# Latent and grouped-query cross-attention layers, then a mixture-of-experts feed-forward

A Trainium2 kernel in raw Bass, and a series of changes to it. Each change is traced through the code, then its result is given.

For each of four batches the kernel runs a first attention layer of 16 heads (four blocks of four units) and a second layer of 8 key/value blocks with four query units each, then all batches go through 16 routed experts and one further expert. SP loads inputs and weights, the pool engine (GpSimd) splits weights into high and low parts and takes inverse roots, and the tensor engine (PE) runs matmuls and transposes through the eight banks of `ps`. The scalar engine (ACT) computes exponentials, squares and high parts, and the vector engine (DVE) computes maxima, low parts and residual additions. The SBUF buffers are views of two arenas, several of them used as alternating halves. Counting semaphores that are never reset order everything; their thresholds are computed from the batch, block, unit and step, and some carry a starting count.

## The inputs

The reference program's inputs, by name, type and shape:

~~~text
x: float32 [4, 256, 512]
ctx_4096: float32 [4, 1601, 512]
mask_1x1xSxS2_ff0: float32 [1, 1, 256, 1601]
L0_xattn_Wq_d: float32 [512, 64]
L0_xattn_W_qk: float32 [64, 512]
L0_xattn_Wkv_d: float32 [512, 32]
L0_xattn_Wv_u: float32 [32, 512]
L0_ffn_gate_w: float32 [8, 512]
L0_ffn_base_w: float32 [512, 512]
L0_ffn_base_b: float32 [512]
L0_ffn_lora_A: float32 [8, 16, 512]
L0_ffn_lora_B: float32 [8, 512, 16]
L1_xattn_Wq: float32 [4096, 512]
L1_xattn_Wk: float32 [1024, 512]
L1_xattn_Wv: float32 [1024, 512]
L1_xattn_Wo: float32 [512, 4096]
L1_xattn_q_norm_w: float32 [128]
L1_xattn_k_norm_w: float32 [128]
L1_ffn_gate_w: float32 [16, 512]
L1_ffn_bias: float32 [16]
L1_ffn_Wg: float32 [16, 256, 512]
L1_ffn_Wu: float32 [16, 256, 512]
L1_ffn_Wd: float32 [16, 512, 256]
L1_ffn_Sg: float32 [256, 512]
L1_ffn_Su: float32 [256, 512]
L1_ffn_Sd: float32 [512, 256]
~~~

## The kernel

This version passes the check below. Parts that the changes do not touch are left out, as marked.

~~~python
from contextlib import ExitStack
import concourse.bass as bass
from concourse import mybir
F32 = mybir.dt.float32
F32R = mybir.dt.float32r
ALU = mybir.AluOpType
ACT = mybir.ActivationFunctionType
AX_X = mybir.AxisListType.X
P = 128
B, S, D = 4, 256, 512
NK = 1601
NKP = NK + 1
KT = D // P
QT = S // P
TT = -(-NK // P)
LAST = NK - (TT - 1) * P
STEPS = -(-TT // 2)
H0, LQ, LKV = 16, 64, 32
E0, R0 = 8, 16
KVH, GRP, HD = 8, 4, 128
E1, INNER, TOPK = 16, 256, 4
TOK = B * S // P
BLK0 = H0 // GRP
BLKS = BLK0 + KVH
UNITS = BLKS * GRP
EPS = 1e-5
NEG = -3.0e38
CHUNKS = [(0, 512), (512, 288), (800, 512), (1312, 290)]
HALVES = [(0, 800), (800, 801)]
AG = E0 * R0 + E0
def keys_in(t):
    return P if t < TT - 1 else LAST
def xattn_ffn_kernel(nc, x, ctx_t, mask, wqd, wqk, wdkv, wvu, ag_t, base_t, base_b, lora_b, wk, wv, wq, wo,
                     norms, gate_t, gate_bias, wg, wu, wd, out, x_mid):
    with ExitStack() as ctx:
        def sem(name):
            return ctx.enter_context(nc.semaphore(name))
        R_COLS, F_COLS = 35732, 17470
        arena_r = ctx.enter_context(nc.sbuf_tensor("arena_r", [P, R_COLS], F32R))
        arena_f = ctx.enter_context(nc.sbuf_tensor("arena_f", [P, F_COLS], F32))
        ps = ctx.enter_context(nc.psum_tensor("ps", [P, 8, 512], F32))
        top = {"r": 0, "f": 0}
        def take(which, *dims, at=None):
            n = 1
            for d in dims:
                n *= d
            arena = arena_r if which == "r" else arena_f
            if at is None:
                at = top[which]
                top[which] += n
            assert at + n <= (R_COLS if which == "r" else F_COLS), (which, at + n)
            v = arena[:, at:at + n]
            if len(dims) == 2:
                v = v.rearrange("p (a b) -> p a b", b=dims[1])
            if len(dims) == 3:
                v = v.rearrange("p (a b c) -> p a b c", b=dims[1], c=dims[2])
            return v
        def raw(v):
            return v.bitcast(F32)
# ... lines 60 to 121 left out
        def s_half(h, n):
            return ps[:, 2 * h:2 * h + 2, :].rearrange("p a b -> p (a b)")[:, 0:n]
        def strided(view, off, *dims):
            a = view[:, off:off + 1]
            return bass.AP(tensor=a.tensor, offset=a.offset, ap=[list(a.ap[0])] + [list(d) for d in dims])
        def step_cols(k):
            return (P, slice(0, 512)) if k < STEPS - 1 else (LAST, slice(0, S))
        LOW, RES, TRN = (0, 1), (2, 3), (6, 7)
        SCORE_STEPS = {0: (0, 0), 1: (0, 1), 3: (1, 0), 4: (1, 1)}
        EXP_STEPS = {2: 0, 5: 1}
        OUT_STEPS = {2: 0, 5: 1}
        Q_AT, K_LAG = 2, 4
        T, Y, U = (4, 5), 6, 7
# ... lines 135 to 192 left out
        pe_y = sem("pe_y")
        dve_y = sem("dve_y")
        pe_low = sem("pe_low")
        pe_res = sem("pe_res")
# ... lines 197 to 213 left out
        act_xg = sem("act_xg")
        dve_xlo = sem("dve_xlo")
        pe_lg = sem("pe_lg")
        act_lg = sem("act_lg")
        dve_cw = sem("dve_cw")
        pe_gu = sem("pe_gu")
        act_sil = sem("act_sil")
        dve_z = sem("dve_z")
        act_z = sem("act_z")
        dve_zl = sem("dve_zl")
        pe_dn = sem("pe_dn")
        dve_dn = sem("dve_dn")
        S0, PT0, PP0, AV0, U0_, Z0, DN0 = 2, 2, STEPS, 2, 2, 2, 4
        LN_PER_B = 3
        SPLIT0, SPLITB = 5, 6
        xnT_all = [take("r", KT, TOK * P, at=i * KT * TOK * P) for i in range(2)]
        er_at = 2 * KT * TOK * P
        E_R = 2 * KT * INNER + 2 * D
        ew = [[take("r", E_R, at=er_at + (2 * b + i) * E_R) for i in range(2)] for b in range(2)]
        z_hl = [take("r", 2, TOK * P, at=er_at + 4 * E_R + i * 2 * TOK * P) for i in range(2)]
        def gu_w(buf, part, which):
            return ew[buf][part][:, which * KT * INNER:(which + 1) * KT * INNER].rearrange(
                "p (k i) -> p k i", i=INNER)
        def dn_w(buf, part):
            return ew[buf][part][:, 2 * KT * INNER:].rearrange("p (k n) -> p k n", n=D)
# ... lines 239 to 250 left out
        rank = take("f", TOK, E1, at=m_at + 2400)
        wsum = take("f", TOK, at=m_at + 2528)
        cmp1 = [take("f", TOK * E1 * E1, at=m_at), take("f", TOK * E1 * E1, at=m_at + 2540)]
        assert m_at + 2540 + TOK * E1 * E1 <= const_at
        CONSTS = 11
        def wait_alone(eng, *waits):
            for s_, value in waits:
                eng.wait_ge(s_, value)
            eng.sem_inc(alone[eng.engine], 1)
        block = ctx.enter_context(nc.Block())
        @block.sync
        def _(sp):
            for dst, src in ((mask_sb, mask.rearrange("t p k -> p t k")), (wqd_sb, wqd), (wvu_sb, wvu),
                             (norm_w, norms)):
                sp.dma_start(dst, src).then_inc(dma_const, 16)
            def load(n, slot, dst, src):
                sp.wait_ge(pool_split, n - 1)
                sp.dma_start(dst, src).then_inc(dma_raw[slot], 16)
            def kv_part(slot):
                return raw_w[:, slot, 0:KT * HD].rearrange("p (k d) -> p k d", d=HD)
            sp.dma_start(kv_part(0), wdkv).then_inc(dma_raw[0], 16)
            sp.dma_start(kv_part(1), wk[0]).then_inc(dma_raw[1], 16)
            load(2, 0, kv_part(0), wv[0])
            load(3, 1, raw_w[:, 1, :], wq[0, 0])
            load(4, 0, raw_w[:, 0, :], wq[0, 1])
            with sp.Fori(0, B) as b:
                sp.wait_ge(pe_pT, b * (UNITS * STEPS) + PP0)
                for k in range(KT):
                    sp.dma_start(ctx_raw[k], ctx_t[b, k]).then_inc(dma_ctx[k], 16)
                sp.wait_ge(dma_x_out, b * 16)
                sp.dma_start(xb, x[b].rearrange("t p d -> p t d")).then_inc(dma_x, 16)
                with sp.Fori(0, BLK0) as k:
                    sp.wait_ge(pe_q0, b * BLK0 + k)
                    sp.dma_start(wqk_sb[0:LQ], wqk[k]).then_inc(dma_wqk, 16)
                sp.wait_ge(pe_pT, b * (UNITS * STEPS) + H0 * STEPS + PP0)
                for dst, src in ((base_sb, base_t), (ag_sb, ag_t), (lorab_sb, lora_b),
                                 (baseb_sb[0:1], base_b)):
                    sp.dma_start(dst, src).then_inc(dma_ffn, 16)
                with sp.Fori(0, KVH) as g:
                    n = b * (KVH * SPLITB) + g * SPLITB + SPLIT0
                    load(n, 1, raw_w[:, 1, :], wo[g, 0])
                    load(n + 1, 0, kv_part(0), wk[g + 1])
                    load(n + 2, 1, kv_part(1), wv[g + 1])
                    load(n + 3, 0, raw_w[:, 0, :], wo[g, 1])
                    load(n + 4, 1, raw_w[:, 1, :], wq[g + 1, 0])
                    load(n + 5, 0, raw_w[:, 0, :], wq[g + 1, 1])
                sp.wait_ge(dve_y, (b + 1) * (UNITS * QT))
                sp.dma_start(x_mid[b].rearrange("t p d -> p t d"), xb).then_inc(dma_x_out, 16)
            sp.wait_ge(dma_x_out, B * 16)
            sp.wait_ge(pe_y, B * UNITS * QT)
            sp.dma_start(x_all.rearrange("p (b t) d -> p b t d", t=QT),
                         x_mid.rearrange("b t p d -> p b t d")).then_inc(dma_xall, 16)
            sp.wait_ge(pool_split, B * KVH * SPLITB + SPLIT0)
            sp.dma_start(gate_sb, gate_t).then_inc(dma_gate, 16)
            sp.dma_start(bias_sb, gate_bias).then_inc(dma_gate, 16)
            base = B * KVH * SPLITB + SPLIT0
            def load_expert(e, slot):
                n = KT * INNER
                sp.dma_start(raw_e[slot][:, 0:n], wg[e]).then_inc(dma_raw[slot], 16)
                sp.dma_start(raw_e[slot][:, n:2 * n], wu[e]).then_inc(dma_raw[slot], 16)
                sp.dma_start(raw_e[slot][:, 2 * n:], wd[e]).then_inc(dma_raw[slot], 16)
# ... lines 312 to 318 left out
            load_expert(E1, 0)
            sp.wait_ge(dve_dn, (E1 + 1) * TOK + DN0)
            sp.dma_start(out.rearrange("b t p d -> p b t d"),
                         x_all.rearrange("p (b t) d -> p b t d", t=QT)).then_inc(dma_out, 16)
            sp.wait_ge(dma_out, 16)
        @block.gpsimd
        def _(pool):
            def step(ins):
                ins.then_inc(pool_const, 1)
# ... lines 328 to 342 left out
            def kv_raw(slot):
                return raw_w[:, slot, 0:KT * HD].rearrange("p (k d) -> p k d", d=HD)
            def q_raw(slot):
                return raw_w[:, slot, :].rearrange("p (k d) -> p k d", d=2 * HD)
            def split_chunk(slot, loads, dsts, src, hi_n):
                pool.wait_ge(dma_raw[slot], loads)
                wait_alone(pool)
                pool.tensor_copy(dsts[0], src).then_inc(pool_tmp, 1)
                pool.wait_ge(pool_tmp, hi_n)
                return pool.tensor_tensor(dsts[1], src, raw(dsts[0]), ALU.subtract)
            def pick(hl, *idx):
                return [hl[0][idx], hl[1][idx]]
# ... lines 355 to 360 left out
            TMP_BLK = 1 + TT + SPLITB + 2
            TMP_B = LN_PER_B + KVH * TMP_BLK
            def inverse_root(dst, src, mul, add, tmp_n):
                wait_alone(pool)
                n = dst.shape[-1]
                pool.tensor_scalar(mid[:, 0:n], src, mul, add, ALU.mult, ALU.add).then_inc(pool_tmp, 1)
                pool.wait_ge(pool_tmp, tmp_n)
                return pool.tensor_tensor(dst, mid[:, 0:n], half_exp[:, 0:n], ALU.pow)
            with pool.Fori(0, B) as b:
# ... lines 370 to 375 left out
                with pool.Fori(0, KVH) as g:
                    blk = b * KVH + g
                    t0 = b * TMP_B + g * TMP_BLK + (5 + LN_PER_B)
                    pool.wait_ge(act_qss, blk * (QT * GRP) + QT * GRP)
                    inverse_root(rq, qss, 1.0, HD * EPS, t0 + 1).then_inc(pool_rq, 1)
                    pool.wait_ge(pool_rq, blk + 1)
                    for t in range(TT):
                        n = keys_in(t)
                        wait_alone(pool, (act_kss, blk * TT + (t + 1)))
                        pool.tensor_scalar(mid[0:n, 0:1], ssq[0:n, t:t + 1], 1.0 / HD, EPS, ALU.mult,
                                           ALU.add).then_inc(pool_tmp, 1)
# ... lines 387 to 392 left out
                    def split_o(pair, slot, loads, m):
                        for i in range(2):
                            j = 2 * pair + i
                            head = b * UNITS + g * GRP + (H0 + j)
                            pool.wait_ge(pe_y, head * QT - QT)
                            ins = split_chunk(slot, loads, pick(wo_hl, every, i),
                                              raw_w[:, slot, i * D:(i + 1) * D], m + (i + 1))
                            ins.then_inc(pool_wo, 1)
                        return ins
                    split_o(0, 1, ld + 48, m)
                    pool.wait_ge(pool_wo, blk * GRP + 2)
                    pool.sem_inc(pool_split, 1)
                    pool.wait_ge(pe_kv, blk * TT + TT)
                    split_chunk(0, ld + 64, pick(wkv_hl, every, 0), kv_raw(0), m + 3).then_inc(pool_split, 1)
                    split_chunk(1, ld + 64, pick(wkv_hl, every, 1), kv_raw(1), m + 4).then_inc(pool_split, 1)
                    split_o(1, 0, ld + 80, m + 4)
                    pool.wait_ge(pool_wo, blk * GRP + 4)
                    pool.sem_inc(pool_split, 1)
                    split_chunk(1, ld + 80, pick(wq_hl, every, 0), q_raw(1), m + 7).then_inc(pool_split, 1)
                    split_chunk(0, ld + 96, pick(wq_hl, every, 1), q_raw(0), m + 8).then_inc(pool_split, 1)
            t1 = 5 + B * TMP_B
            pool.wait_ge(dve_var, B * LN_PER_B * QT + TOK)
            inverse_root(rstd, mv[:, :, 1], 1.0, EPS, t1 + 1).then_inc(pool_rstd, 1)
            pool.wait_ge(pe_y, B * UNITS * QT)
            def split_expert(e, slot, loads, tmp_n):
                pool.wait_ge(dma_raw[slot], loads)
                wait_alone(pool)
                pool.tensor_copy(ew[slot][0], raw_e[slot]).then_inc(pool_tmp, 1)
                pool.wait_ge(pool_tmp, tmp_n)
                pool.tensor_tensor(ew[slot][1], raw_e[slot], raw(ew[slot][0]),
                                   ALU.subtract).then_inc(pool_split, 1)
            had = [16 * (3 + 3 * B * KVH), 16 * (2 + 3 * B * KVH)]
            for e in range(2):
                split_expert(e, e, had[e] + 48, t1 + 2 + e)
# ... lines 427 to 430 left out
            pool.wait_ge(pe_dn, (E1 - 1) * TOK)
            split_expert(None, 0, had[0] + 48 * 9, t1 + 2 + E1)
        def unit_mm(pe, dst, left, right, parts, start, stop):
            for n, (a, c) in enumerate(parts):
                ins = pe.matmul(dst, left[a], right[c], start=start and n == 0,
                                stop=stop and n == len(parts) - 1)
            return ins
        THREE = ((0, 0), (0, 1), (1, 0))
        @block.tensor
        def _(pe):
            pe.sem_inc(pe_pT, PP0)
            pe.sem_inc(pe_av, AV0)
            pe.wait_ge(pool_const, CONSTS)
            pe.wait_ge(dma_const, 64)
            def transpose_x(ln):
                pe.wait_ge(dve_xn, ln * QT + QT)
                for k in range(KT):
                    for q in range(QT):
                        c = (k % 2) * S + q * P
                        ins = pe.transpose(ps[:, T[k // 2], c:c + P], nat[:, q, k * P:(k + 1) * P], ident)
                    if k % 2:
                        ins.then_inc(pe_xn, 1)
            def units(u0_, layer, b, blk_in_b):
                def scores(j, q, h):
                    u = u0_ + j
                    pe.wait_ge(dve_s, u * 4 + (2 * q + h + 1 - 2 + S0))
                    for i in range(2):
                        c0, n = CHUNKS[2 * h + i]
# ... lines 459 to 466 left out
                def transposes(j, k):
                    u = u0_ + j
                    if k == 0:
                        pe.wait_ge(act_p, u * QT + QT)
                    pe.wait_ge(dve_pT, u * STEPS + (k + 1 - 2 + PT0))
                    for i in range(min(2, TT - 2 * k)):
                        t = 2 * k + i
                        n = keys_in(t)
                        for q in range(QT):
                            c = i * S + q * P
                            ins = pe.transpose(ps[0:n, T[(j + k) % 2], c:c + P],
                                               probs[:, j % 2, q, t * P:t * P + n], ident)
                    ins.then_inc(pe_pT, 1)
                def values(j, k):
                    u = u0_ + j
                    pe.wait_ge(dve_pT, u * STEPS + (k + 1 + PT0))
                    if k == 0:
                        pe.wait_ge(dve_u, u + (1 - 2 + U0_))
                    dst = ps[:, U, (j % 2) * S:(j % 2 + 1) * S]
                    for i in range(min(2, TT - 2 * k)):
# ... lines 487 to 489 left out
                        first, last = t == 0, t == TT - 1
                        if layer == 0:
                            ins = unit_mm(pe, dst, [v0[0:n, t, :]] * 1, right, ((0, 0), (0, 1)), first, last)
                        else:
                            ins = unit_mm(pe, dst, [v[0:n, t, :] for v in v_hl], right, THREE, first, last)
                    ins.then_inc(pe_av, 1)
                def outputs(j, q):
                    u = u0_ + j
                    if q == 0:
                        pe.wait_ge(dve_u, u + (1 + U0_))
                        if layer == 1:
                            pe.wait_ge(pool_wo, (b * KVH + blk_in_b) * GRP + (j + 1))
                    pe.wait_ge(dve_y, u * QT + q)
                    qs = slice(q * P, (q + 1) * P)
                    if layer == 0:
                        ins = pe.matmul(ps[:, Y, 0:LKV], u0[:, j % 2, qs],
                                        wvu_sb[:, bass.ds(blk_in_b * (GRP * LKV) + j * LKV, LKV)], start=True, stop=True)
                    else:
                        ins = unit_mm(pe, ps[:, Y, :], [v[:, j % 2, qs] for v in uT_hl],
                                      [v[:, j % 2, :] for v in wo_hl], THREE, True, True)
                    ins.then_inc(pe_y, 1)
                for q in range(QT):
                    for h in range(2):
                        scores(0, q, h)
                for j in range(GRP):
                    transposes(j, 0)
                    for k in range(STEPS):
                        if k + 1 < STEPS:
                            transposes(j, k + 1)
                        if j + 1 < GRP and k in SCORE_STEPS:
# ... lines 520 to 525 left out
            with pe.Fori(0, B) as b:
# ... lines 527 to 551 left out
                with pe.Fori(0, BLK0) as k:
                    blk = b * BLK0 + k
                    u0_ = b * UNITS + k * GRP
                    pe.wait_ge(dma_wqk, blk * 16 + 16)
                    pe.wait_ge(dve_pT, u0_ * STEPS + PT0)
                    for j in range(GRP):
                        ins = pe.matmul(ps[:, T[j // 2], (j % 2) * S:(j % 2 + 1) * S], wqk_sb[0:LQ, j, :],
                                        cqT[0:LQ, :], start=True, stop=True)
                    ins.then_inc(pe_q0, 1)
                    pe.wait_ge(dve_q0, blk * 4 + 4)
                    units(u0_, 0, b, k)
                transpose_x(b * LN_PER_B + 1)
                pe.wait_ge(act_xnT, b * LN_PER_B * 2 + 4)
# ... lines 565 to 578 left out
                    pe.wait_ge(dve_lw, b * QT + (q + 1))
                    pe.transpose(ps[:, TRN[q], 0:P], lw[:, q, :], ident).then_inc(pe_lw, 1)
                for q in range(QT):
                    pe.wait_ge(act_lw, b * QT + (q + 1))
                    pe.matmul(ps[:, RES[q], :], lwT[:, q, :], lorab_sb, start=False,
                              stop=True).then_inc(pe_res, 1)
                transpose_x(b * LN_PER_B + 2)
                wait_alone(pe, (dve_xnT, b * 2 + 2))
                with pe.Fori(0, KVH) as g:
                    blk = b * KVH + g
                    u0_ = b * UNITS + g * GRP + H0
                    pe.wait_ge(pool_split, blk * SPLITB + SPLIT0)
                    pe.wait_ge(dve_y, u0_ * QT)
                    for q in range(QT):
                        for pair in range(2):
                            for k in range(KT):
                                ins = unit_mm(pe, ps[:, (Y, U)[q], pair * S:(pair + 1) * S],
                                              [v[:, k, q * P:(q + 1) * P] for v in xnT_hl],
                                              [v[:, pair, k, :] for v in wq_hl], THREE, k == 0,
                                              k == KT - 1)
                        ins.then_inc(pe_q, 1)
                    def kv_tile(t):
                        if t >= 4:
                            pe.wait_ge(dve_kn, blk * TT + (t - 3))
                            pe.wait_ge(dve_v, blk * TT + (t - 3))
                        n = keys_in(t)
                        dst = ps[0:n, t % 4, 0:2 * HD].rearrange("p (w d) -> p w d", d=HD)
                        for k in range(KT):
                            ins = unit_mm(pe, dst, [v[:, k, t * P:t * P + n] for v in ctx_hl],
                                          [v[:, :, k, :] for v in wkv_hl], THREE, k == 0, k == KT - 1)
                        ins.then_inc(pe_kv, 1)
                    def k_transpose(t):
                        pe.wait_ge(dve_kn, blk * TT + (t + 1))
                        c = t // 4
                        if t % 4 == 0:
                            if c < 2:
                                pe.wait_ge(dve_qT, blk * 2 + 2)
                            else:
                                pe.wait_ge(dve_kT, blk * 4 + (c - 1))
                        n = keys_in(t)
                        ins = pe.transpose(ps[:, T[c % 2], (t % 4) * P:(t % 4) * P + n],
                                           knat[0:n, t % 4, :], ident[0:n, 0:n])
                        ins.then_inc(pe_knat, 1)
                    for t in range(TT):
                        kv_tile(t)
                        if t == Q_AT:
                            pe.wait_ge(dve_qn, blk * QT + QT)
                            pe.wait_ge(dve_pT, u0_ * STEPS + PT0)
                            for j in range(GRP):
                                for q in range(QT):
# ... lines 629 to 659 left out
            def expert(e, buf):
                pe.wait_ge(pool_split, base + 1 + e)
                for c in range(2):
                    for it in range(2):
                        n = 2 * c + it
                        pe.wait_ge(dve_z, e * 4 + (n + 1 - 2 + Z0))
                        for which in range(2):
                            w = [gu_w(buf, part, which) for part in range(2)]
# ... lines 668 to 673 left out
                for t in range(TOK):
                    pe.wait_ge(dve_zl, e * 4 + ((2 if t < TOK // 2 else 4) + Z0))
                    pe.wait_ge(dve_dn, e * TOK + (t + 1 - 4 + DN0))
                    for it in range(2):
                        ins = unit_mm(pe, ps[:, 4 + t % 4, :], [v[:, it, t * P:(t + 1) * P] for v in z_hl],
# ... lines 679 to 686 left out
        def _(act):
            act.preload_act_table(ACT.Exp)
            def copy(dst, src, **kw):
                return act.activation(dst, src, ACT.Copy, **kw)
            def xnT_copies(ln, layer1):
                for i in range(2):
                    act.wait_ge(pe_xn, ln * 2 + (i + 1))
                    dst = (xnT_hl[0] if layer1 else xnT_f)[:, 2 * i:2 * i + 2, :]
                    copy(dst, ps[:, T[i], :].rearrange("p (k s) -> p k s", s=S)).then_inc(act_xnT, 1)
            def units(u0_, layer):
                def exps(j, q):
                    u = u0_ + j
                    act.wait_ge(dve_max, u * QT + (q + 1))
                    act.activation(probs[:, j % 2, q, 0:NK], probs[:, j % 2, q, 0:NK], ACT.Exp,
                                   bias=negmax[:, j % 2, q:q + 1],
                                   accum_out=rowsum[:, j % 2, q:q + 1]).then_inc(act_p, 1)
                def highs(j, k):
                    u = u0_ + j
                    act.wait_ge(pe_pT, u * STEPS + (k + 1 + PP0))
                    act.wait_ge(pe_av, u * STEPS + (k + 1 - 2 + AV0))
                    buf = (j + k) % 2
                    n, c = step_cols(k)
                    copy(pT_hl[0][0:n, buf, c], ps[0:n, T[buf], c]).then_inc(act_pT, 1)
                def head(j):
                    u = u0_ + j
                    act.wait_ge(pe_av, (u + 1) * STEPS + AV0)
                    src = ps[:, U, (j % 2) * S:(j % 2 + 1) * S]
                    dst = u0 if layer == 0 else uT_hl[0]
                    copy(dst[:, j % 2, :], src).then_inc(act_u, 1)
                for q in range(QT):
                    exps(0, q)
                for j in range(GRP):
                    for k in range(STEPS):
                        highs(j, k)
                        if j + 1 < GRP and k in EXP_STEPS:
                            exps(j + 1, EXP_STEPS[k])
                    head(j)
            with act.Fori(0, B) as b:
                for k in range(KT):
                    act.wait_ge(dma_ctx[k], b * 16 + 16)
                    if k == 0:
                        act.wait_ge(pe_kv, b * (KVH * TT))
                    copy(ctx_hl[0][:, k, 0:NK], ctx_raw[k]).then_inc(act_ctx, 1)
                for i in range(2):
                    act.wait_ge(pe_xn, b * (LN_PER_B * 2) + (i + 1))
                    act.wait_ge(dve_ctx, b * KT + KT)
                    copy(xnT_f[:, 2 * i:2 * i + 2, :],
                         ps[:, T[i], :].rearrange("p (k s) -> p k s", s=S)).then_inc(act_xnT, 1)
                for c, (c0, n) in enumerate(CHUNKS):
                    act.wait_ge(pe_k0, b * 4 + (c + 1))
                    n = min(n, NK - c0)
                    copy(k0[:, c0:c0 + n], ps[:, c, 0:n]).then_inc(act_k0, 1)
                for c in range(4):
                    act.wait_ge(pe_v0, b * 4 + (c + 1))
                    if c < 3:
                        copy(v0[:, 4 * c:4 * c + 4, :],
                             ps[:, T[c % 2], :].rearrange("p (t d) -> p t d", d=P)).then_inc(act_v0, 1)
                    else:
                        copy(v0[0:LAST, TT - 1, :], ps[0:LAST, T[c % 2], 0:P]).then_inc(act_v0, 1)
                with act.Fori(0, BLK0) as kk:
                    act.wait_ge(pe_q0, b * BLK0 + kk + 1)
                    for i in range(2):
                        copy(q0[:, 2 * i:2 * i + 2, :],
                             ps[:, T[i], :].rearrange("p (k s) -> p k s", s=S),
                             scale=float(LKV) ** -0.5).then_inc(act_q0, 1)
                    units(b * UNITS + kk * GRP, 0)
                xnT_copies(b * LN_PER_B + 1, False)
                act.wait_ge(dve_gate, b + 1)
                act.activation(g_e, g_a, ACT.Exp).then_inc(act_ge, 1)
                for q in range(QT):
                    act.wait_ge(pe_lw, b * QT + (q + 1))
                    copy(lwT[:, q, :], ps[:, TRN[q], 0:P]).then_inc(act_lw, 1)
                xnT_copies(b * LN_PER_B + 2, True)
                with act.Fori(0, KVH) as g:
                    blk = b * KVH + g
                    for q in range(QT):
                        act.wait_ge(pe_q, blk * QT + (q + 1))
                        for j in range(GRP):
                            n = q * GRP + j
                            act.wait_ge(act_qss, blk * (QT * GRP) + max(n - 1, 0))
                            act.activation(junk[:, n % 2, :], ps[:, (Y, U)[q], j * P:(j + 1) * P],
                                           ACT.Square, accum_out=qss[:, n:n + 1]).then_inc(act_qss, 1)
                    act.wait_ge(act_qss, blk * (QT * GRP) + QT * GRP)
                    def kv(t):
                        n = keys_in(t)
                        act.wait_ge(pe_kv, blk * TT + (t + 1))
                        act.wait_ge(act_kss, blk * TT + max(t - 1, 0))
                        act.activation(junk[0:n, t % 2, :], ps[0:n, t % 4, 0:P], ACT.Square,
                                       accum_out=ssq[0:n, t:t + 1]).then_inc(act_kss, 1)
                        copy(v_hl[0][0:n, t, :], ps[0:n, t % 4, P:2 * P]).then_inc(act_v, 1)
                    def kT(c):
                        act.wait_ge(pe_knat, blk * TT + min(4 * c + 4, TT))
                        n = min(512, NK - 512 * c)
                        copy(kT_hl[0][:, 512 * c:512 * c + n], ps[:, T[c % 2], 0:n],
                             scale=norm_w[:, 1:2]).then_inc(act_kT, 1)
                    for t in range(TT):
                        kv(t)
                        if t == Q_AT:
                            for i in range(2):
# ... lines 786 to 791 left out
                    for c in range(2, 4):
                        kT(c)
                    act.wait_ge(act_kss, blk * TT + TT)
                    units(b * UNITS + g * GRP + H0, 1)
            for t in range(TOK):
                act.wait_ge(pe_mx, t + 1)
# ... lines 798 to 805 left out
            act.preload_act_table(ACT.Silu)
            act.sem_inc(act_z, Z0)
            def expert(e):
                def silu(n):
                    act.wait_ge(pe_gu, e * 4 + (n + 1))
                    act.wait_ge(dve_z, e * 4 + (n + 1 - 2 + Z0))
                    act.activation(sil[:, n % 2, :], ps[:, 2 * (n % 2), :], ACT.Silu).then_inc(act_sil, 1)
                def high(n):
                    act.wait_ge(dve_z, e * 4 + (n + 1 + Z0))
                    c, it = n // 2, n % 2
                    copy(z_hl[0][:, it, c * 512:(c + 1) * 512], zf[:, n % 2, :]).then_inc(act_z, 1)
                silu(0)
                for n in range(1, 4):
                    silu(n)
                    high(n - 1)
                high(3)
            with act.Fori(0, E1 + 1) as e:
                expert(e)
        @block.vector
        def _(dve):
            dve.sem_inc(dve_s, S0)
            dve.sem_inc(dve_pT, PT0)
            dve.sem_inc(dve_u, U0_)
            dve.sem_inc(dve_z, Z0)
            dve.sem_inc(dve_zl, Z0)
            dve.wait_ge(pool_const, CONSTS)
            dve.wait_ge(dma_const, 64)
            dve.sem_inc(dve_dn, DN0)
            def low(dst, src, hi):
                return dve.tensor_tensor(dst, src, raw(hi), ALU.subtract)
            def layernorm(ln):
                for q in range(QT):
                    dve.bn_stats(stats[:, q, :], xb[:, q, :]).then_inc(dve_stat, 1)
                for q in range(QT):
                    wait_alone(dve, (dve_stat, ln * QT + (q + 1)))
                    dve.bn_aggr(mv[:, q, :], stats[:, q, :]).then_inc(dve_var, 1)
                dve.wait_ge(pool_rstd, ln + 1)
                for q in range(QT):
                    dve.tensor_scalar(nat[:, q, :], xb[:, q, :], mv[:, q, 0:1], rstd[:, q:q + 1],
                                      ALU.subtract, ALU.mult).then_inc(dve_xn, 1)
            def units(u0_, layer, kk):
                def maxima(j, q, h):
                    u = u0_ + j
                    n = u * 4 + (2 * q + h + 1)
                    dve.wait_ge(pe_s, n)
                    if q == 0 and h == 0:
                        dve.wait_ge(pe_pT, u * STEPS + (PP0 - STEPS))
                    p = j % 2
                    k0_, w = HALVES[h]
                    dst = probs[:, p, q, k0_:k0_ + w]
                    if h == 1:
                        dve.wait_ge(dve_s, n - 1 + S0)
                    wait_alone(dve)
                    first = NEG if h == 0 else mx_a[:, p, q:q + 1]
# ... lines 860 to 866 left out
                    if h == 1:
                        dve.wait_ge(dve_s, n + S0)
                        dve.tensor_scalar(negmax[:, p, q:q + 1], mx[:, p, q:q + 1], -1.0, None,
                                          ALU.mult).then_inc(dve_max, 1)
                def lows(j, k):
                    u = u0_ + j
                    buf = (j + k) % 2
                    n, c = step_cols(k)
                    dve.wait_ge(act_pT, u * STEPS + (k + 1))
                    low(pT_hl[1][0:n, buf, c], ps[0:n, T[buf], c],
                        pT_hl[0][0:n, buf, c]).then_inc(dve_pT, 1)
                def head(j):
                    u = u0_ + j
                    p = j % 2
                    dve.wait_ge(act_u, u + 1)
                    dve.reciprocal(rinv[:, p, :], rowsum[:, p, :]).then_inc(dve_rinv, 1)
                    if layer == 0:
                        dve.sem_inc(dve_u, 1)
                    else:
                        low(uT_hl[1][:, p, :], ps[:, U, p * S:(p + 1) * S],
                            uT_hl[0][:, p, :]).then_inc(dve_u, 1)
                def add_out(j, q):
                    u = u0_ + j
                    dve.wait_ge(pe_y, u * QT + (q + 1))
                    if q == 0:
                        dve.wait_ge(dve_rinv, u + 1)
                    if layer == 0:
                        cols = xb[:, q, bass.ds(kk * (GRP * LKV) + j * LKV, LKV)]
                        src = ps[:, Y, 0:LKV]
                    else:
                        cols, src = xb[:, q, :], ps[:, Y, :]
                    dve.scalar_tensor_tensor(out=cols, in0=src, scalar=rinv[:, j % 2, q:q + 1], in1=cols,
                                             op0=ALU.mult, op1=ALU.add).then_inc(dve_y, 1)
                for q in range(QT):
                    for h in range(2):
# ... lines 902 to 913 left out
            LINKS = 9
            def link(b, ins):
                link_n[0] += 1
                ins.then_inc(dve_link, 1)
                dve.wait_ge(dve_link, b * LINKS + link_n[0])
            def ranks(b, score, rank, work, n, e):
                rows, cols = (e, n), (e, n)
                per_j = strided(score, 0, (e, n), (0, e), (1, e))
                per_e = strided(score, 0, (e, n), (1, e), (0, e))
                before = strided(tri[:, 0, :], 0, (0, n), (E1, e), (1, e))
                gt, eq = [strided(w, 0, (e * e, n), (e, e), (1, e)) for w in work]
                dve.tensor_tensor(gt, per_j, per_e, ALU.is_gt).then_inc(dve_cmp, 1)
                link(b, dve.tensor_tensor(eq, per_j, per_e, ALU.is_equal))
                link(b, dve.tensor_tensor(eq, eq, before, ALU.mult))
                link(b, dve.tensor_tensor(gt, gt, eq, ALU.add))
                link(b, dve.tensor_reduce(rank, gt, AX_X, ALU.add))
            with dve.Fori(0, B) as b:
# ... lines 931 to 937 left out
                for c, (c0, n) in enumerate(CHUNKS):
# ... lines 939 to 941 left out
                    low(cols, ps[P // 2:, c, 0:n], cols).then_inc(dve_k0, 1)
                with dve.Fori(0, BLK0) as kk:
                    blk = b * BLK0 + kk
                    for i in range(2):
                        dve.wait_ge(act_q0, blk * 2 + (i + 1))
                        for row in (LKV, 3 * LKV):
                            cols = q0[row:row + LKV, 2 * i:2 * i + 2, :]
                            dve.scalar_tensor_tensor(
                                out=cols,
                                in0=ps[row:row + LKV, T[i], :].rearrange("p (k s) -> p k s", s=S),
                                scalar=float(LKV) ** -0.5, in1=raw(cols), op0=ALU.mult,
                                op1=ALU.subtract).then_inc(dve_q0, 1)
                    units(b * UNITS + kk * GRP, 0, kk)
                dve.wait_ge(dve_y, b * (UNITS * QT) + H0 * QT)
                layernorm(b * LN_PER_B + 1)
                link_n[0] = 0
                dve.wait_ge(pe_low, b * QT + QT)
                link(b, dve.tensor_copy(gate, ps[:, LOW[0]:LOW[0] + 2, E0 * R0:AG]))
                link(b, dve.tensor_reduce(g_m, gate, AX_X, ALU.max))
                dve.tensor_tensor(g_a, gate, strided(g_m, 0, (1, QT), (0, E0)),
                                  ALU.subtract).then_inc(dve_gate, 1)
                ranks(b, gate, g_rank, cmp0, QT, E0)
                dve.wait_ge(act_ge, b + 1)
                link(b, dve.scalar_tensor_tensor(out=g_a, in0=g_rank, scalar=2.0, in1=g_e, op0=ALU.is_lt,
                                                 op1=ALU.mult))
                link(b, dve.tensor_reduce(g_sum, g_a, AX_X, ALU.add))
# ... lines 968 to 995 left out
                    def v_low(t):
                        n = keys_in(t)
                        dve.wait_ge(act_v, blk * TT + (t + 1))
                        low(v_hl[1][0:n, t, :], ps[0:n, t % 4, P:2 * P],
                            v_hl[0][0:n, t, :]).then_inc(dve_v, 1)
                    def k_norm(t):
                        n = keys_in(t)
                        dve.wait_ge(pool_rk, blk * TT + (t + 1))
                        if t >= 4:
                            dve.wait_ge(pe_knat, blk * TT + (t - 3))
                        dve.tensor_scalar(knat[0:n, t % 4, :], ps[0:n, t % 4, 0:P], rk[0:n, t:t + 1], None,
                                          ALU.mult).then_inc(dve_kn, 1)
                    def kT(c):
                        dve.wait_ge(act_kT, blk * 4 + (c + 1))
                        n = min(512, NK - 512 * c)
                        cols = slice(512 * c, 512 * c + n)
                        dve.scalar_tensor_tensor(out=kT_hl[1][:, cols], in0=ps[:, T[c % 2], 0:n],
                                                 scalar=norm_w[:, 1:2], in1=raw(kT_hl[0][:, cols]),
                                                 op0=ALU.mult, op1=ALU.subtract).then_inc(dve_kT, 1)
# ... lines 1015 to 1040 left out
            def x_low(t):
                dve.wait_ge(act_xg, t + 1)
                cols = xnT_all[0][:, :, t * P:(t + 1) * P]
                low(xnT_all[1][:, :, t * P:(t + 1) * P],
                    ps[:, T[t % 2], :].rearrange("p (k s) -> p k s", s=P), cols).then_inc(dve_xlo, 1)
# ... lines 1046 to 1068 left out
            def expert(e):
                def product(n):
                    dve.wait_ge(act_sil, e * 4 + (n + 1))
                    dve.wait_ge(dve_zl, e * 4 + (n + 1 - 2 + Z0))
                    dve.wait_ge(act_z, e * 4 + (n + 1 - 2 + Z0))
                    dve.tensor_tensor(zf[:, n % 2, :], sil[:, n % 2, :], ps[:, 2 * (n % 2) + 1, :],
                                      ALU.mult).then_inc(dve_z, 1)
                def z_low(n):
                    dve.wait_ge(act_z, e * 4 + (n + 1 + Z0))
                    c, it = n // 2, n % 2
                    cols = slice(c * 512, (c + 1) * 512)
                    low(z_hl[1][:, it, cols], zf[:, n % 2, :], z_hl[0][:, it, cols]).then_inc(dve_zl, 1)
# ... lines 1081 to 1092 left out
def kernel(**inputs):
# ... lines 1094 to 1097 left out
    def rows(w, n):
        r = w.reshape(w.shape[:-2] + (w.shape[-2] // P, P, n))
        return np.swapaxes(r, -3, -2)
    def ahead(w):
        return np.concatenate([w, w[:1]], axis=0)
# ... lines 1103 to 1138 left out
    for name, v in laid.items():
        v = np.ascontiguousarray(v)
        arrays[f"in_{name}"] = v
        args[name] = nc.dram_tensor(f"in_{name}", v.shape, mybir.dt.from_np(v.dtype),
                                    kind="ExternalInput").ap()
    args["out"] = nc.dram_tensor("out_x", (B, QT, P, D), F32, kind="ExternalOutput").ap()
    args["x_mid"] = nc.dram_tensor("x_mid", (B, QT, P, D), F32, kind="Internal").ap()
# ... lines 1146 to 1149 left out
~~~

## The check

Each version is built for the chip and then run in the instruction-level simulator with its race detector on. The run must end, and the outputs must be finite and agree with the reference within bounds. A version can fail by a data race (a PSUM bank conflict among them), a semaphore race, a deadlock, NaN or inf, wrong values, a read of memory that it has not written, or a refusal by the build. The simulator fills memory that was never written with NaN and refuses most reads of bytes that still belong to an earlier tile.

## Change 1, to the kernel above

~~~diff
--- before.py
+++ after.py
@@ -223,7 +223,7 @@
         dve_zl = sem("dve_zl")
         pe_dn = sem("pe_dn")
         dve_dn = sem("dve_dn")
-        S0, PT0, PP0, AV0, U0_, Z0, DN0 = 2, 2, STEPS, 2, 2, 2, 4
+        S0, PT0, PP0, AV0, U0_, Z0, DN0, Y0, Q0, X0 = 2, 2, STEPS + 1, 2, 2, 2, 4, 1, 1, 16
         LN_PER_B = 3
         SPLIT0, SPLITB = 5, 6
         xnT_all = [take("r", KT, TOK * P, at=i * KT * TOK * P) for i in range(2)]
@@ -260,6 +260,7 @@
         block = ctx.enter_context(nc.Block())
         @block.sync
         def _(sp):
+            sp.sem_inc(dma_x_out, X0)
             for dst, src in ((mask_sb, mask.rearrange("t p k -> p t k")), (wqd_sb, wqd), (wvu_sb, wvu),
                              (norm_w, norms)):
                 sp.dma_start(dst, src).then_inc(dma_const, 16)
@@ -277,10 +278,10 @@
                 sp.wait_ge(pe_pT, b * (UNITS * STEPS) + PP0)
                 for k in range(KT):
                     sp.dma_start(ctx_raw[k], ctx_t[b, k]).then_inc(dma_ctx[k], 16)
-                sp.wait_ge(dma_x_out, b * 16)
+                sp.wait_ge(dma_x_out, b * 16 + X0)
                 sp.dma_start(xb, x[b].rearrange("t p d -> p t d")).then_inc(dma_x, 16)
                 with sp.Fori(0, BLK0) as k:
-                    sp.wait_ge(pe_q0, b * BLK0 + k)
+                    sp.wait_ge(pe_q0, b * BLK0 + k + Q0)
                     sp.dma_start(wqk_sb[0:LQ], wqk[k]).then_inc(dma_wqk, 16)
                 sp.wait_ge(pe_pT, b * (UNITS * STEPS) + H0 * STEPS + PP0)
                 for dst, src in ((base_sb, base_t), (ag_sb, ag_t), (lorab_sb, lora_b),
@@ -294,9 +295,9 @@
                     load(n + 3, 0, raw_w[:, 0, :], wo[g, 1])
                     load(n + 4, 1, raw_w[:, 1, :], wq[g + 1, 0])
                     load(n + 5, 0, raw_w[:, 0, :], wq[g + 1, 1])
-                sp.wait_ge(dve_y, (b + 1) * (UNITS * QT))
+                sp.wait_ge(dve_y, (b + 1) * (UNITS * QT) + Y0)
                 sp.dma_start(x_mid[b].rearrange("t p d -> p t d"), xb).then_inc(dma_x_out, 16)
-            sp.wait_ge(dma_x_out, B * 16)
+            sp.wait_ge(dma_x_out, B * 16 + X0)
             sp.wait_ge(pe_y, B * UNITS * QT)
             sp.dma_start(x_all.rearrange("p (b t) d -> p b t d", t=QT),
                          x_mid.rearrange("b t p d -> p b t d")).then_inc(dma_xall, 16)
@@ -440,6 +441,7 @@
         def _(pe):
             pe.sem_inc(pe_pT, PP0)
             pe.sem_inc(pe_av, AV0)
+            pe.sem_inc(pe_q0, Q0)
             pe.wait_ge(pool_const, CONSTS)
             pe.wait_ge(dma_const, 64)
             def transpose_x(ln):
@@ -499,7 +501,7 @@
                         pe.wait_ge(dve_u, u + (1 + U0_))
                         if layer == 1:
                             pe.wait_ge(pool_wo, (b * KVH + blk_in_b) * GRP + (j + 1))
-                    pe.wait_ge(dve_y, u * QT + q)
+                    pe.wait_ge(dve_y, u * QT + (q + Y0))
                     qs = slice(q * P, (q + 1) * P)
                     if layer == 0:
                         ins = pe.matmul(ps[:, Y, 0:LKV], u0[:, j % 2, qs],
@@ -588,7 +590,7 @@
                     blk = b * KVH + g
                     u0_ = b * UNITS + g * GRP + H0
                     pe.wait_ge(pool_split, blk * SPLITB + SPLIT0)
-                    pe.wait_ge(dve_y, u0_ * QT)
+                    pe.wait_ge(dve_y, u0_ * QT + Y0)
                     for q in range(QT):
                         for pair in range(2):
                             for k in range(KT):
@@ -725,7 +727,7 @@
                 for k in range(KT):
                     act.wait_ge(dma_ctx[k], b * 16 + 16)
                     if k == 0:
-                        act.wait_ge(pe_kv, b * (KVH * TT))
+                        act.wait_ge(pe_pT, b * (UNITS * STEPS) + PP0)
                     copy(ctx_hl[0][:, k, 0:NK], ctx_raw[k]).then_inc(act_ctx, 1)
                 for i in range(2):
                     act.wait_ge(pe_xn, b * (LN_PER_B * 2) + (i + 1))
@@ -744,7 +746,7 @@
                     else:
                         copy(v0[0:LAST, TT - 1, :], ps[0:LAST, T[c % 2], 0:P]).then_inc(act_v0, 1)
                 with act.Fori(0, BLK0) as kk:
-                    act.wait_ge(pe_q0, b * BLK0 + kk + 1)
+                    act.wait_ge(pe_q0, b * BLK0 + kk + (1 + Q0))
                     for i in range(2):
                         copy(q0[:, 2 * i:2 * i + 2, :],
                              ps[:, T[i], :].rearrange("p (k s) -> p k s", s=S),
@@ -763,7 +765,8 @@
                         act.wait_ge(pe_q, blk * QT + (q + 1))
                         for j in range(GRP):
                             n = q * GRP + j
-                            act.wait_ge(act_qss, blk * (QT * GRP) + max(n - 1, 0))
+                            if n >= 2:
+                                act.wait_ge(act_qss, blk * (QT * GRP) + (n - 1))
                             act.activation(junk[:, n % 2, :], ps[:, (Y, U)[q], j * P:(j + 1) * P],
                                            ACT.Square, accum_out=qss[:, n:n + 1]).then_inc(act_qss, 1)
                     act.wait_ge(act_qss, blk * (QT * GRP) + QT * GRP)
@@ -827,6 +830,7 @@
             dve.sem_inc(dve_pT, PT0)
             dve.sem_inc(dve_u, U0_)
             dve.sem_inc(dve_z, Z0)
+            dve.sem_inc(dve_y, Y0)
             dve.sem_inc(dve_zl, Z0)
             dve.wait_ge(pool_const, CONSTS)
             dve.wait_ge(dma_const, 64)
@@ -952,7 +956,7 @@
                                 scalar=float(LKV) ** -0.5, in1=raw(cols), op0=ALU.mult,
                                 op1=ALU.subtract).then_inc(dve_q0, 1)
                     units(b * UNITS + kk * GRP, 0, kk)
-                dve.wait_ge(dve_y, b * (UNITS * QT) + H0 * QT)
+                dve.wait_ge(dve_y, b * (UNITS * QT) + (H0 * QT + Y0))
                 layernorm(b * LN_PER_B + 1)
                 link_n[0] = 0
                 dve.wait_ge(pe_low, b * QT + QT)
~~~

The change adds starting counts to `dve_y`, `pe_q0` and `dma_x_out`, raises `PP0` by one, guards the `ctx_hl[0]` copy by `pe_pT` instead of `pe_kv`, and skips the first two `act_qss` waits per block. Two things are to be checked: whether every wait on the four seeded semaphores allows for its seed, and whether the `pe_pT` threshold implies that all earlier matmul reads of `ctx_hl` have finished.

The seeds are 16 on `dma_x_out`, 1 on `pe_q0`, 1 on `dve_y` and `PP0` = 8 on `pe_pT`, each issued ahead of its engine's first wait. A batch adds 96 to `dve_y`: SP waits for 96(b+1)+1, DVE for 96b+33, PE for 2u+q+1 and `u0_ * QT + Y0`. On `pe_q0` SP waits for 4b+k+1 and ACT for 4b+kk+2. `dma_x_out` is awaited at 16b+16 and finally at 80, the seed plus four stores. In `maxima`, 7u+1 is 8+7(u-1). Each of these waits counts the events it counted before.

In block 8b-1 ACT's `kv` at t = 12 waits until `pe_kv` is 104b; only then does `units` run, whose `exps` raise `act_p`. That block's `transposes` wait on `act_p`, so `pe_pT` reaches 336b+8 only behind those tiles. The Trainium skill's page "TensorE: Matmul & The Clock Gate" has matmuls complete in program order, so older reads are over too.

The skipped `act_qss` waits asked for 8·blk, which ACT passed after the previous block's q loop.

Verdict: it passes the check.

Result: the version passed the check.

## Change 2, on top of change 1

~~~diff
--- before.py
+++ after.py
@@ -773,7 +773,8 @@
                     def kv(t):
                         n = keys_in(t)
                         act.wait_ge(pe_kv, blk * TT + (t + 1))
-                        act.wait_ge(act_kss, blk * TT + max(t - 1, 0))
+                        if t >= 2:
+                            act.wait_ge(act_kss, blk * TT + (t - 1))
                         act.activation(junk[0:n, t % 2, :], ps[0:n, t % 4, 0:P], ACT.Square,
                                        accum_out=ssq[0:n, t:t + 1]).then_inc(act_kss, 1)
                         copy(v_hl[0][0:n, t, :], ps[0:n, t % 4, P:2 * P]).then_inc(act_v, 1)
~~~

The change makes `kv(t)` on the scalar engine wait on `act_kss` only from `t = 2` onward, with the same thresholds there. Two things are to be checked: whether the first two `Square` writes to `junk` in a block are ordered after every earlier write to those halves, and whether `ssq` columns 0 and 1 are overwritten only after the previous block's reads of them.

For t = 0 and t = 1 the removed threshold `blk * TT + max(t - 1, 0)` is 13·blk. `act_kss` gains 13 per block, and ACT waits `act.wait_ge(act_kss, blk * TT + TT)` before each second-layer block's `units`, so it has already waited for 13·blk when block blk begins; block 0 needs zero. The q loop writes `junk` eight times, four times per half, and `act.wait_ge(act_qss, blk * (QT * GRP) + QT * GRP)` stands between those writes and the first tile. Both halves are free at t = 0 and 1.

The pool engine reads `ssq[0:n, t:t + 1]`, while ACT raises `act_kss`, so the dropped threshold said nothing about that reader. `k_norm` waits on `pool_rk` for the `rk` column made from the read, then raises `dve_kn`. `k_transpose` waits on `dve_kn` and raises `pe_knat`. ACT's `kT` at c = 3 waits for `pe_knat` at 13·blk+13. ACT therefore enters the next block behind all 13 pool reads, columns 0 and 1 included.

Verdict: it passes the check.

Result: the version passed the check.

## Change 3, on top of change 2

~~~diff
--- before.py
+++ after.py
@@ -727,7 +727,7 @@
                 for k in range(KT):
                     act.wait_ge(dma_ctx[k], b * 16 + 16)
                     if k == 0:
-                        act.wait_ge(pe_pT, b * (UNITS * STEPS) + PP0)
+                        act.wait_ge(pe_kv, b * (KVH * TT))
                     copy(ctx_hl[0][:, k, 0:NK], ctx_raw[k]).then_inc(act_ctx, 1)
                 for i in range(2):
                     act.wait_ge(pe_xn, b * (LN_PER_B * 2) + (i + 1))
~~~

The change makes the first `ctx_hl[0]` copy of each batch wait on `pe_kv` at `b * (KVH * TT)` instead of on `pe_pT`. Two things are to be checked: whether that `pe_kv` count covers every earlier tensor-engine read of `ctx_hl[0]`, and whether no other ordering in the batch's opening depended on the scalar engine's wait on `pe_pT`.

`kv_tile` raises `pe_kv` on a tile's last matmul, and 8 blocks of 13 tiles add 104 per batch. The threshold `b * (KVH * TT)` is 104b, the last tile of batch b-1. The Trainium skill's page "TensorE: Matmul & The Clock Gate" states that matmuls complete in program order, so every matmul issued ahead of that tile has read its operands. The `transposes`, `values` and `outputs` behind it work on `probs`, `v_hl`, `uT_hl` and `wo_hl`. The count covers the `ctx_hl[0]` reads; at b = 0 it is 0 and there are none.

The dropped wait asked `pe_pT` for 336b+8. In unit 48b-1 ACT's `highs` at k = 6 already waited for `u * STEPS + (k + 1 + PP0)` = 7(48b-1)+7+8 = 336b+8, the same number. The copy also still waits `act.wait_ge(dma_ctx[k], b * 16 + 16)`, and SP issues those loads only after its own `sp.wait_ge(pe_pT, b * (UNITS * STEPS) + PP0)`, at b = 0 too. Whatever follows the copy stays behind the same transposes.

Verdict: it passes the check.

Result: the version passed the check.

## Change 4, to the kernel above

~~~diff
--- before.py
+++ after.py
@@ -770,7 +770,8 @@
                     def kv(t):
                         n = keys_in(t)
                         act.wait_ge(pe_kv, blk * TT + (t + 1))
-                        act.wait_ge(act_kss, blk * TT + max(t - 1, 0))
+                        if t >= 2:
+                            act.wait_ge(act_kss, blk * TT + (t - 1))
                         act.activation(junk[0:n, t % 2, :], ps[0:n, t % 4, 0:P], ACT.Square,
                                        accum_out=ssq[0:n, t:t + 1]).then_inc(act_kss, 1)
                         copy(v_hl[0][0:n, t, :], ps[0:n, t % 4, P:2 * P]).then_inc(act_v, 1)
~~~

The change drops the `act_kss` wait in `kv(t)` for the first two key tiles of each block and keeps it, at the same thresholds, for the rest. Two things are to be checked: whether the preceding `act_qss` and `act_kss` waits order all earlier `junk` writes before these tiles, and whether the first two `ssq` writes follow the pool engine's reads from the previous block.

Two kinds of `Square` write `junk` on ACT: eight per block in the q loop, counted by `act_qss`, and thirteen per block in `kv`, counted by `act_kss`. The q loop is closed by `act.wait_ge(act_qss, blk * (QT * GRP) + QT * GRP)`, which all eight must pass before `kv` starts. The previous block's thirteen were closed by `act.wait_ge(act_kss, blk * TT + TT)` ahead of `units`. That value is the next block's 13·blk, exactly what the two dropped waits asked for. At t = 2 the kept wait asks for 13·blk+1, the t = 0 write to the same half.

Columns 0 and 1 of `ssq` are read by `pool.tensor_scalar` after a wait on `act_kss`. The `rk` column that follows from the read is used in `k_norm`, which first waits on `pool_rk` and then raises `dve_kn`. `k_transpose` waits on `dve_kn` before raising `pe_knat`, and ACT's `kT` at c = 3 waits for 13·blk+13 on `pe_knat`. ACT passes that in the previous block, so the new writes to both columns come after those reads.

Verdict: it passes the check.

Result: the version passed the check.

## Change 5, to the kernel above

~~~diff
--- before.py
+++ after.py
@@ -725,7 +725,7 @@
                 for k in range(KT):
                     act.wait_ge(dma_ctx[k], b * 16 + 16)
                     if k == 0:
-                        act.wait_ge(pe_kv, b * (KVH * TT))
+                        act.wait_ge(pe_pT, b * (UNITS * STEPS) + PP0)
                     copy(ctx_hl[0][:, k, 0:NK], ctx_raw[k]).then_inc(act_ctx, 1)
                 for i in range(2):
                     act.wait_ge(pe_xn, b * (LN_PER_B * 2) + (i + 1))
~~~

The change makes the scalar engine's first `ctx_hl[0]` copy of each batch wait on `pe_pT` at `b * (UNITS * STEPS) + PP0` instead of on `pe_kv`. Two things are to be checked: whether reaching that count implies that every `kv_tile` read of `ctx_hl[0]` in the previous batch has finished, and whether the count is reachable in every batch without the tensor engine first needing this copy.

Here `PP0` is 7 and each unit's `transposes` add 7 to `pe_pT`, so 336b+7 stands for the seed and all 48 units of every earlier batch. Batch b-1 ends with block 8b-1. That block's `transposes` wait on `act_p`, which `exps` raises, and ACT reaches those `exps` only after `act.wait_ge(pe_kv, blk * TT + (t + 1))` has gone up to 13(8b-1)+13 = 104b. `kv_tile` raises `pe_kv` on its last matmul, and the Trainium skill's page "TensorE: Matmul & The Clock Gate" has matmuls complete in program order. Reaching 336b+7 therefore implies that all 104b tiles have read `ctx_hl[0]`.

`pe.sem_inc(pe_pT, PP0)` precedes the tensor engine's first wait, so batch 0's threshold of 7 is met without any copy. For later batches the count comes from transposes of batch b-1, while the waiting copy belongs to batch b. ACT has in fact passed the number already: `highs` in unit 48b-1 at k = 6 waits for 7(48b-1)+7+7 = 336b+7. The new wait closes no circle.

Verdict: it passes the check.

Result: the version passed the check.
